# Attention inner loop: four per-chunk step lists replaced by one per-pair order, with transposes, projections and score rows moved across chunk boundaries

A Trainium2 kernel in raw Bass, reviewed for correctness before it was run.

## The reference

~~~python
import numpy as np
import jax
import jax.numpy as jnp
def _softmax(x, axis=-1):
    return jax.nn.softmax(x, axis=axis)
def _gelu(x):
    return jax.nn.gelu(x, approximate=True)
def _silu(x):
    return jax.nn.silu(x)
def _sigmoid(x):
    return jax.nn.sigmoid(x)
def _layernorm(x, axis=-1, eps=1e-05):
    m = jnp.mean(x, axis=axis, keepdims=True)
    v = jnp.var(x, axis=axis, keepdims=True)
    return (x - m) / jnp.sqrt(v + eps)
def _scatter_add(tgt, idx, src, axis=0):
    return tgt.at[idx].add(src)
def _segment_sum(src, seg, n):
    return jax.ops.segment_sum(src, seg, n)
kernel_name = 'mk_seq_preln_d1_jaxref_r8_ea5418'
def setup_inputs(seed: int=0):
    np.random.seed(seed)
    _w = jnp.asarray
    def _L0_attn_setup():
        import jax, jax.numpy as jnp
        import numpy as np
        key = jax.random.key(seed)
        ks = jax.random.split(key, 5)
        B, S, D = (1, 512, 256)
        H, Dh = (16, 128)
        scale = 1.0 / np.sqrt(D).astype(np.float32)
        return {'x': jax.random.normal(ks[0], (B, S, D), dtype=jnp.float32), 'W_K': jax.random.normal(ks[1], (H, Dh, D), dtype=jnp.float32) * scale, 'W_Q': jax.random.normal(ks[2], (H, Dh, D), dtype=jnp.float32) * scale, 'W_V': jax.random.normal(ks[3], (H, Dh, D), dtype=jnp.float32) * scale, 'W_O': jax.random.normal(ks[4], (D, H * Dh), dtype=jnp.float32) * scale}
    _L0_attn_in = _L0_attn_setup()
    def _L0_ffn_setup():
        import jax, jax.numpy as jnp
        import numpy as np
        E = 32
        G = 8
        TOPK_GROUP = 4
        K = 8
        SCALE = 2.5
        H = 256
        I = 128
        SI = 256
        def _route(x, router_weight, bias):
            T = x.shape[0]
            logits = jnp.einsum('th,eh->te', x.astype(jnp.float32), router_weight.astype(jnp.float32))
            scores = jax.nn.sigmoid(logits)
            sc = scores + bias
            grp = sc.reshape(T, G, E // G)
            group_scores = jax.lax.top_k(grp, 2)[0].sum(-1)
            gidx = jax.lax.top_k(group_scores, TOPK_GROUP)[1]
            gmask = jnp.zeros((T, G), sc.dtype).at[jnp.arange(T)[:, None], gidx].set(1.0)
            smask = jnp.repeat(gmask, E // G, axis=1)
            sc_masked = jnp.where(smask > 0, sc, 0.0)
            topk_idx = jax.lax.top_k(sc_masked, K)[1]
            topk_w = jnp.take_along_axis(scores, topk_idx, axis=1)
            topk_w = topk_w / (topk_w.sum(-1, keepdims=True) + 1e-20)
            topk_w = topk_w * SCALE
            return (topk_idx, topk_w)
        key = jax.random.key(seed)
        ks = jax.random.split(key, 9)
        B, S = (2, 256)
        std = 0.02
        return {'hidden_states': jax.random.normal(ks[0], (B, S, H), jnp.float32), 'router_weight': jax.random.normal(ks[1], (E, H), jnp.float32) * std, 'e_score_correction_bias': jnp.zeros((E,), jnp.float32), 'gate_proj': jax.random.normal(ks[2], (E, I, H), jnp.float32) * std, 'up_proj': jax.random.normal(ks[3], (E, I, H), jnp.float32) * std, 'down_proj': jax.random.normal(ks[4], (E, H, I), jnp.float32) * std, 'shared_gate': jax.random.normal(ks[5], (SI, H), jnp.float32) * std, 'shared_up': jax.random.normal(ks[6], (SI, H), jnp.float32) * std, 'shared_down': jax.random.normal(ks[7], (H, SI), jnp.float32) * std}
    _L0_ffn_in = _L0_ffn_setup()
    _d = {'L0_attn_x': _L0_attn_in['x'], 'L0_attn_W_K': _L0_attn_in['W_K'], 'L0_attn_W_Q': _L0_attn_in['W_Q'], 'L0_attn_W_V': _L0_attn_in['W_V'], 'L0_attn_W_O': _L0_attn_in['W_O'], 'L0_ffn_router_weight': _L0_ffn_in['router_weight'], 'L0_ffn_e_score_correction_bias': _L0_ffn_in['e_score_correction_bias'], 'L0_ffn_gate_proj': _L0_ffn_in['gate_proj'], 'L0_ffn_up_proj': _L0_ffn_in['up_proj'], 'L0_ffn_down_proj': _L0_ffn_in['down_proj'], 'L0_ffn_shared_gate': _L0_ffn_in['shared_gate'], 'L0_ffn_shared_up': _L0_ffn_in['shared_up'], 'L0_ffn_shared_down': _L0_ffn_in['shared_down']}
    _x0 = _d['L0_attn_x']
    _d['L0_attn_x'] = jax.random.normal(jax.random.fold_in(jax.random.key(seed), 1), (2, 1024, 256), dtype=_x0.dtype)
    del _x0
    return _d
def reference(L0_attn_x, L0_attn_W_K, L0_attn_W_Q, L0_attn_W_V, L0_attn_W_O, L0_ffn_router_weight, L0_ffn_e_score_correction_bias, L0_ffn_gate_proj, L0_ffn_up_proj, L0_ffn_down_proj, L0_ffn_shared_gate, L0_ffn_shared_up, L0_ffn_shared_down):
    def _L0_attn_ref(x, W_K, W_Q, W_V, W_O):
        import jax, jax.numpy as jnp
        import numpy as np
        b, pos, d_model = x.shape
        d_head = W_K.shape[1]
        k = jnp.einsum('ihd,bpd->biph', W_K, x)
        q = jnp.einsum('ihd,bpd->biph', W_Q, x)
        v = jnp.einsum('ihd,bpd->biph', W_V, x)
        scores = jnp.einsum('biph,biqh->biqp', k, q)
        mask = jnp.tril(jnp.ones((pos, pos), dtype=x.dtype))
        masked = scores * mask - jnp.float32(10000000000.0) * (1.0 - mask)
        attn = jax.nn.softmax(masked / jnp.sqrt(jnp.float32(d_head)), axis=-1)
        z = jnp.einsum('biqp,biph->biqh', attn, v)
        z_flat = jnp.transpose(z, (0, 2, 1, 3)).reshape(b, pos, -1)
        out = jnp.einsum('df,bqf->bqd', W_O, z_flat)
        return out
    def _L0_ffn_ref(hidden_states, router_weight, e_score_correction_bias, gate_proj, up_proj, down_proj, shared_gate, shared_up, shared_down):
        import jax, jax.numpy as jnp
        import numpy as np
        E = 32
        G = 8
        TOPK_GROUP = 4
        K = 8
        SCALE = 2.5
        H = 256
        I = 128
        SI = 256
        def _route(x, router_weight, bias):
            T = x.shape[0]
            logits = jnp.einsum('th,eh->te', x.astype(jnp.float32), router_weight.astype(jnp.float32))
            scores = jax.nn.sigmoid(logits)
            sc = scores + bias
            grp = sc.reshape(T, G, E // G)
            group_scores = jax.lax.top_k(grp, 2)[0].sum(-1)
            gidx = jax.lax.top_k(group_scores, TOPK_GROUP)[1]
            gmask = jnp.zeros((T, G), sc.dtype).at[jnp.arange(T)[:, None], gidx].set(1.0)
            smask = jnp.repeat(gmask, E // G, axis=1)
            sc_masked = jnp.where(smask > 0, sc, 0.0)
            topk_idx = jax.lax.top_k(sc_masked, K)[1]
            topk_w = jnp.take_along_axis(scores, topk_idx, axis=1)
            topk_w = topk_w / (topk_w.sum(-1, keepdims=True) + 1e-20)
            topk_w = topk_w * SCALE
            return (topk_idx, topk_w)
        B, S, Hd = hidden_states.shape
        x = hidden_states.reshape(-1, Hd)
        T = x.shape[0]
        topk_idx, topk_w = _route(x, router_weight, e_score_correction_bias)
        topk_w = topk_w.astype(x.dtype)
        coeff = jnp.zeros((T, E), x.dtype).at[jnp.arange(T)[:, None], topk_idx].add(topk_w)
        def body(acc, ws):
            g, u, d, c = ws
            h = jax.nn.silu(x @ g.T) * (x @ u.T)
            return (acc + c[:, None] * (h @ d.T), None)
        out, _ = jax.lax.scan(body, jnp.zeros_like(x), (gate_proj, up_proj, down_proj, coeff.T))
        shared = jax.nn.silu(x @ shared_gate.T) * (x @ shared_up.T) @ shared_down.T
        return (out + shared).reshape(B, S, Hd)
    x = L0_attn_x
    x = x + _L0_attn_ref(_layernorm(x, axis=-1), L0_attn_W_K, L0_attn_W_Q, L0_attn_W_V, L0_attn_W_O)
    x = x + _L0_ffn_ref(_layernorm(x, axis=-1), L0_ffn_router_weight, L0_ffn_e_score_correction_bias, L0_ffn_gate_proj, L0_ffn_up_proj, L0_ffn_down_proj, L0_ffn_shared_gate, L0_ffn_shared_up, L0_ffn_shared_down)
    return x
_drawn_inputs = setup_inputs
def setup_inputs(seed=0):
    import zlib
    import numpy as np
    out = dict(_drawn_inputs(seed))
    spreads = {'L0_ffn_e_score_correction_bias': (0.0, 0.8)}
    factors = {'L0_ffn_router_weight': 8.0,
     'L0_ffn_gate_proj': 5.846,
     'L0_ffn_up_proj': 5.78,
     'L0_ffn_down_proj': 5.789,
     'L0_ffn_shared_gate': 3.684,
     'L0_ffn_shared_up': 3.647,
     'L0_ffn_shared_down': 3.64}
    for name, (base, spread) in spreads.items():
        noise = np.random.default_rng([zlib.crc32(name.encode()), seed]).standard_normal(out[name].shape)
        drawn = base * np.exp(spread * noise) if base else spread * noise
        out[name] = jnp.asarray(drawn.astype(out[name].dtype))
    for name, factor in factors.items():
        out[name] = (out[name] * factor).astype(out[name].dtype)
    return out
~~~

## The kernel before

This version passed the check below.

Parts that the change does not touch are left out, as marked.

~~~python
import concourse.bass as bass
import numpy as np
from concourse import mybir
from contextlib import ExitStack
F32 = mybir.dt.float32
F32R = mybir.dt.float32r
BF16 = mybir.dt.bfloat16
ALU = mybir.AluOpType
ACT = mybir.ActivationFunctionType
AX = mybir.AxisListType
P = 128
B, S, D = 2, 1024, 256
H, DH = 16, 128
E, I, SI = 32, 128, 256
G, TOPG, TOPK = 8, 4, 8
SCALE = 2.5
EPS = 1e-5
MASKED = -1.0e30
NEVER = -3.0e38
ND = D // P
NT = S // P
NQ = 512
NC = S // NQ
BC = NQ // P
PAIRS = H // 2
NORM_OWN = 3 * NT + 5
EX = E + SI // I
STEPS = [
    "X X T0 T1 X V0 T2 V1 R0 T3 V2 X V3 R1 R2 W0 R3 W1",
    "X T0 T1 X V0 T2 V1 T3 V2 R0 T4 V3 T5 V4 R1 T6 V5 T7 V6 R2 V7 R3 W0 W1",
    "X T0 T1 X V0 T2 V1 R0 T3 V2 X V3 R1 R2 W0 R3 W1",
    "X T0 T1 X V0 T2 V1 T3 V2 R0 T4 V3 T5 V4 R1 T6 V5 T7 V6 R2 V7 R3 X W0 W1",
]
STEPS = [[(word[0], int(word[1:] or 0)) for word in step.split()] for step in STEPS]
PROJ = [(1, "q", 0), (1, "k", 0), (1, "q", 1), (1, "k", 1),
        (0, "q", 0), (0, "k", 0), (0, "q", 1), (0, "k", 1)] + [(None, "v", n) for n in range(NT // 2)]
X_OWN = 4
ROWS = 2 * NT
TRS = 2 * (BC + NT)
BANKED = TRS + 2 * 2 * NC
def layer(nc, x, w_a, w_b, w_o, router, bias, experts, out):
    with ExitStack() as ctx:
        def dram(name, shape):
            return nc.dram_tensor(name, shape, F32, kind="Internal").ap()
        coeff_dram = [dram(f"coeff_{b}", [EX, S]) for b in range(B)]
        acc = ctx.enter_context(nc.sbuf_tensor("acc", [P, B * NT, D], F32))
        xT_hi = ctx.enter_context(nc.sbuf_tensor("xT_hi", [P, ND, B * S], F32R))
        xT_lo = ctx.enter_context(nc.sbuf_tensor("xT_lo", [P, ND, B * S], F32R))
        ident = ctx.enter_context(nc.sbuf_tensor("ident", [P, P], F32))
        with ExitStack() as part:
            attention(nc, part, x, w_a, w_b, w_o, acc, xT_hi, xT_lo, ident)
        with ExitStack() as part:
            mixture(nc, part, router, bias, experts, coeff_dram, acc, xT_hi, xT_lo, ident, out)
def flat(t):
    return t[:, :, :].rearrange("p a b -> p (a b)")
def norm_scratch(sb):
    return dict(stats=sb("stats", [P, NT, 6], F32), mv=sb("mv", [P, NT, 2], F32),
                std=sb("std", [P, NT], F32), inv=sb("inv", [P, NT], F32),
                tmp=sb("tmp", [P, NT], F32), var=sb("var", [P, NT], F32))
def norm_vector(dve, b, acc, xn, n, s_own, own, s_std_in, s_std_out, n_std):
    for t in range(NT):
        dve.bn_stats(n["stats"][:, t, :], acc[:, b * NT + t, :]).then_inc(s_own, 1)
    own += NT
    dve.wait_ge(s_own, own)
    for t in range(NT):
        dve.bn_aggr(n["mv"][:, t, :], n["stats"][:, t, :]).then_inc(s_own, 1)
    own += NT
    dve.wait_ge(s_own, own)
    dve.tensor_scalar(n["var"][:, :], n["mv"][:, :, 1], EPS, None, ALU.add).then_inc(s_std_in, 1)
    dve.wait_ge(s_std_out, n_std)
    dve.reciprocal(n["inv"][:, :], n["std"][:, :]).then_inc(s_own, 1)
    own += 1
    dve.wait_ge(s_own, own)
    dve.tensor_tensor(n["tmp"][:, :], n["inv"][:, :], n["inv"][:, :], ALU.mult).then_inc(s_own, 1)
    own += 1
    dve.wait_ge(s_own, own)
    dve.tensor_tensor(n["std"][:, :], n["tmp"][:, :], n["var"][:, :], ALU.mult).then_inc(s_own, 1)
    own += 1
    dve.wait_ge(s_own, own)
    dve.tensor_scalar(n["tmp"][:, :], n["std"][:, :], -0.5, 1.5, ALU.mult, ALU.add).then_inc(s_own, 1)
    own += 1
    dve.wait_ge(s_own, own)
    dve.tensor_tensor(n["var"][:, :], n["inv"][:, :], n["tmp"][:, :], ALU.mult).then_inc(s_own, 1)
    own += 1
    dve.wait_ge(s_own, own)
    for t in range(NT):
        last = dve.tensor_scalar(xn[:, t, :], acc[:, b * NT + t, :], n["mv"][:, t, 0:1],
                                 n["var"][:, t:t + 1], ALU.subtract, ALU.mult)
        last.then_inc(s_own, 1)
    own += NT
    return own
def attention(nc, ctx, x, w_a, w_b, w_o, acc, xT_hi, xT_lo, ident):
    def sb(name, shape, dt):
        return ctx.enter_context(nc.sbuf_tensor("at_" + name, shape, dt))
    def ps(name, shape):
        return ctx.enter_context(nc.psum_tensor("at_" + name, shape, F32))
    def sem(name):
        return ctx.enter_context(nc.semaphore("at_" + name))
# ... lines 99 to 114 left out
    prob = [sb(f"prob{c}", [P, BC, NQ * (c + 1)], F32) for c in range(NC)]
    pT_hi = [sb(f"pT_hi{n}", [P, NQ], F32R) for n in range(3)]
    pT_lo = [sb(f"pT_lo{n}", [P, NQ], F32R) for n in range(3)]
    pL_hi, pL_lo = sb("pL_hi", [P, 2 * P], F32R), sb("pL_lo", [P, 2 * P], F32R)
    z_hi, z_lo = sb("z_hi", [P, NQ], F32R), sb("z_lo", [P, NQ], F32R)
    zero = sb("zero", [P, 1], F32)
    neg_max = sb("neg_max", [P, NT], F32)
    row_sum = sb("row_sum", [P, NC, BC], F32)
    inv_sum = sb("inv_sum", [P, NC, BC], F32)
    ps_s = [ps(f"ps_s{n}", [P, S]) for n in range(2)]
    ps_t = [ps(f"ps_t{n}", [P, NQ]) for n in range(2)]
    ps_z = ps("ps_z", [P, NQ])
    ps_x = ps("ps_x", [P, NQ])
    s_load = [sem(f"load{b}") for b in range(B)]
    s_raw_a, s_raw_b = sem("raw_a"), sem("raw_b")
    s_raw_o = [sem(f"raw_o{a}") for a in range(2)]
    s_const = sem("const")
    s_own = sem("own")
    s_std_in, s_std_out = sem("std_in"), sem("std_out")
    s_xt, s_xt_hi, s_xt_lo = sem("xt"), sem("xt_hi"), sem("xt_lo")
    s_a, s_b, s_v1 = sem("split_a"), sem("split_b"), sem("split_v1")
    s_o = [sem(f"split_o{a}") for a in range(2)]
    s_pool = sem("pool_hi")
    s_scores, s_max, s_exp = sem("scores"), sem("max"), sem("exp")
    s_bank, s_hi, s_bank_free = sem("bank"), sem("pT_hi"), sem("bank_free")
    s_pv = sem("pv")
    s_x, s_x_hi, s_x_free = sem("x"), sem("x_hi"), sem("x_free")
    s_z_hi, s_z_lo = sem("z_hi"), sem("z_lo")
    s_inv = sem("inv_sum")
    EXP0, BANK0, PV0, X0 = 2, 2, 3, 1
    NX = len(PROJ)
    XT = 2 * B * NC
    block = ctx.enter_context(nc.Block())
    def walk(k):
        t0 = [0, BC, BC + NT, 2 * BC + NT][k]
        m0 = t0 + 2 * k
        x_0 = sum(sum(kind == "X" for kind, _ in STEPS[j]) for j in range(k))
        m, n_x = m0, x_0
        for kind, n in STEPS[k]:
            if kind == "T":
                yield kind, n, m
                m += 1
            elif kind == "V":
                yield kind, n, t0 + n
            elif kind == "W":
                yield kind, n, m
                m += 1
            elif kind == "X":
                yield kind, n_x, None
                n_x += 1
            else:
                yield kind, n, None
    def first_t(k):
        return [0, BC, BC + NT, 2 * BC + NT][k]
    def bank_use(k, n):
        return next(m for kind, i, m in walk(k) if kind == "T" and i == n)
    def next_chunk(k):
        return ((k + 1) // 2) % 2, (k + 1) % 2, k == 3
    def width(r):
        return P * (r + 1)
    @block.sync
    def _(sp):
        def load(b):
            sp.dma_start(acc[:, b * NT:(b + 1) * NT, :],
                         x[b].rearrange("(t p) d -> p t d", p=P)).then_inc(s_load[b], 16)
        load(0)
        sp.dma_start(raw_a[:, :], w_a[0]).then_inc(s_raw_a, 16)
        sp.dma_start(raw_b[:, :], w_b[0]).then_inc(s_raw_b, 16)
        sp.dma_start(raw_o[0][:, :], w_o[0]).then_inc(s_raw_o[0], 16)
        load(1)
        def pair(p, now, then):
            sp.wait_ge(s_a, p + 1)
            if then is not None:
                sp.dma_start(raw_a[:, :], w_a[then]).then_inc(s_raw_a, 16)
            sp.wait_ge(s_o[1], p + 1)
            sp.dma_start(raw_o[1][:, :], w_o[now * 2 + 1]).then_inc(s_raw_o[1], 16)
            sp.wait_ge(s_b, p + 1)
            if then is not None:
                sp.dma_start(raw_b[:, :], w_b[then]).then_inc(s_raw_b, 16)
            sp.wait_ge(s_o[0], p + 1)
            if then is not None:
                sp.dma_start(raw_o[0][:, :], w_o[then * 2]).then_inc(s_raw_o[0], 16)
        for b in range(B):
            with sp.Fori(0, PAIRS - 1) as i:
                pair(b * PAIRS + i, i, i + 1)
            pair(b * PAIRS + PAIRS - 1, PAIRS - 1, 0 if b == 0 else None)
    @block.gpsimd
    def _(pool):
        pool.memset(ident[:, :], 0.0).then_inc(s_const, 1)
        pool.memset(ident_bf[:, :], 0.0).then_inc(s_const, 1)
        pool.memset(causal[:, :], 0.0).then_inc(s_const, 1)
        pool.memset(pL_hi[:, 0:P].bitcast(F32), 0.0).then_inc(s_const, 1)
        pool.memset(pL_lo[:, 0:P].bitcast(F32), 0.0).then_inc(s_const, 1)
        pool.memset(zero[:, :], 0.0).then_inc(s_const, 1)
        pool.wait_ge(s_const, 6)
# ... lines 210 to 212 left out
        pool.affine_select(out=causal[:, :], in_=causal[:, :], compare_op=ALU.is_ge, fill=MASKED,
                           base=0, pattern=[[-1, P]], channel_multiplier=1).then_inc(s_const, 1)
        def split(hi, lo, raw, count, done):
            pool.tensor_tensor(hi, raw, zero[:, 0:1].to_broadcast([P, raw.shape[-1]]),
                               ALU.add).then_inc(s_pool, 1)
            pool.wait_ge(s_pool, count + 1)
            pool.tensor_tensor(lo, raw, hi.bitcast(F32), ALU.subtract).then_inc(done, 1)
        pool.sem_inc(s_o[1], 1)
        pool.wait_ge(s_raw_a, 16)
        split(a_hi[:, :], a_lo[:, :], raw_a[:, :], 0, s_a)
        pool.wait_ge(s_raw_b, 16)
        split(b_hi[:, :], b_lo[:, :], raw_b[:, :], 1, s_b)
        pool.wait_ge(s_raw_o[0], 16)
        split(o_hi[0][:, :], o_lo[0][:, :], raw_o[0][:, :], 2, s_o[0])
        def pair(p, then):
            n = 5 * p + 3
            if then:
                pool.wait_ge(s_raw_a, 16 * p + 32)
                pool.wait_ge(s_x, p * NX + NX - X_OWN)
                split(a_hi[:, :], a_lo[:, :], raw_a[:, :], n, s_a)
            pool.wait_ge(s_x_free, X0 + p * NX + NX - X_OWN)
            pool.wait_ge(s_pv, PV0 + p * TRS)
            split(flat(v_hi[1]), flat(v_lo[1]), flat(v_raw), n + 1 if then else n, s_v1)
            pool.wait_ge(s_raw_o[1], 16 * p + 16)
            pool.wait_ge(s_bank, p * BANKED + 1)
            split(o_hi[1][:, :], o_lo[1][:, :], raw_o[1][:, :], n + 2 if then else n + 1, s_o[1])
            if then:
                pool.wait_ge(s_raw_b, 16 * p + 32)
                pool.wait_ge(s_x, p * NX + NX)
                split(b_hi[:, :], b_lo[:, :], raw_b[:, :], n + 3, s_b)
                pool.wait_ge(s_raw_o[0], 16 * p + 32)
                pool.wait_ge(s_pv, PV0 + p * TRS + first_t(2) + 1)
                split(o_hi[0][:, :], o_lo[0][:, :], raw_o[0][:, :], n + 4, s_o[0])
        for b in range(B):
            with pool.Fori(0, PAIRS - 1) as i:
                pair(b * PAIRS + i, True)
            pair(b * PAIRS + PAIRS - 1, b == 0)
    @block.tensor
    def _(pe):
        pe.sem_inc(s_pv, PV0)
        pe.wait_ge(s_const, 9)
        for b in range(B):
            for d in range(ND):
                for c in range(NC):
                    n = (b * ND + d) * NC + c
                    if n >= 2:
                        pe.wait_ge(s_xt_lo, n - 1)
                    pe.wait_ge(s_own, (b + 1) * NORM_OWN)
                    for t in range(BC):
                        last = pe.transpose(ps_t[n % 2][:, t * P:(t + 1) * P],
                                            xn[:, c * BC + t, d * P:(d + 1) * P], ident[:, :])
                    last.then_inc(s_xt, 1)
        pe.wait_ge(s_xt_lo, XT)
        def three(out, w_hi, w_lo, m_hi, m_lo, start, stop):
            pe.matmul(out, w_hi, m_hi, start=start, stop=False)
            pe.matmul(out, w_hi, m_lo, start=False, stop=False)
            return pe.matmul(out, w_lo, m_hi, start=False, stop=stop)
        def project(b, n, x_use, weights):
            a, what, part = PROJ[n]
            pe.wait_ge(s_x_free, X0 + x_use)
            if a == 1:
                pe.wait_ge(s_b, weights)
                w_hi, w_lo = b_hi, b_lo
            else:
                pe.wait_ge(s_a, weights)
                w_hi, w_lo = a_hi, a_lo
            if what == "v":
                for j in range(2):
                    t = b * S + (2 * part + j) * P
                    for d in range(ND):
                        m = slice(512 + d * 2 * DH, 512 + (d + 1) * 2 * DH)
                        last = three(ps_x[:, j * 2 * DH:(j + 1) * 2 * DH],
                                     xT_hi[:, d, t:t + P], xT_lo[:, d, t:t + P],
                                     w_hi[:, m], w_lo[:, m], d == 0, d == ND - 1)
            else:
                at = 0 if what == "q" else ND * DH
                t = b * S + part * NQ
                for d in range(ND):
                    w = slice(at + d * DH, at + (d + 1) * DH)
                    last = three(ps_x[:, :], w_hi[:, w], w_lo[:, w], xT_hi[:, d, t:t + NQ],
                                 xT_lo[:, d, t:t + NQ], d == 0, d == ND - 1)
            last.then_inc(s_x, 1)
        def scores(a, r, row, x_need):
            pe.wait_ge(s_exp, row + EXP0 - 1)
            pe.wait_ge(s_x_free, X0 + x_need)
            q = slice(r * P, (r + 1) * P)
            dst = ps_s[r % 2]
            for k0 in range(0, width(r), NQ):
                k1 = max(min(width(r), k0 + NQ), k0 + 2 * P)
                diagonal = r * P < k1 and r * P >= k0
                last = three(dst[:, k0:k1], q_hi[a][:, q], q_lo[a][:, q], k_hi[a][:, k0:k1],
                             k_lo[a][:, k0:k1], True, not diagonal)
                if diagonal:
                    last = pe.matmul(dst[:, r * P:(r + 1) * P], ident_bf[:, :], causal[:, :],
                                     start=False, stop=True)
            last.then_inc(s_scores, 1)
        def transpose(c, n, bank, use, rows):
            pe.wait_ge(s_bank_free, use + BANK0 - 1)
            pe.wait_ge(s_exp, rows + EXP0)
            for j in range(max(n - c * BC, 0), BC):
                last = pe.transpose(bank[:, j * P:(j + 1) * P],
                                    prob[c][:, j, n * P:(n + 1) * P], ident[:, :])
            last.then_inc(s_bank, 1)
        def times_v(a, c, n, t, t_use):
            pe.wait_ge(s_bank_free, t_use + BANK0 + 1)
            diag = max(n - c * BC, 0)
            if diag == BC - 1:
                m_hi, m_lo, q0 = pL_hi[:, :], pL_lo[:, :], (BC - 2) * P
            else:
                q0 = diag * P
                m_hi, m_lo = pT_hi[t % 3][:, q0:], pT_lo[t % 3][:, q0:]
            three(ps_z[:, q0:], v_hi[a][:, n, :], v_lo[a][:, n, :], m_hi, m_lo, n == 0,
                  n == (c + 1) * BC - 1).then_inc(s_pv, 1)
        def project_out(a, n, bank, use, chunk, weights):
            pe.wait_ge(s_bank_free, use + BANK0 - 1)
            pe.wait_ge(s_z_lo, chunk)
            pe.wait_ge(s_o[a], weights)
            for j in range(2):
                q = slice((2 * n + j) * P, (2 * n + j + 1) * P)
                last = three(bank[:, j * D:(j + 1) * D], z_hi[:, q], z_lo[:, q],
                             o_hi[a][:, :], o_lo[a][:, :], True, True)
            last.then_inc(s_bank, 1)
        def pair(b, p, then):
            for k in range(4):
                a, c = k // 2, k % 2
                na, nc_, is_next = next_chunk(k)
                for kind, n, m in walk(k):
                    if kind == "X":
                        own = n < X_OWN
                        if not own and then is None:
                            continue
                        project(b if own else then, n, NX - X_OWN + p * NX + n,
                                p + 1 if own else p + 2)
                    elif kind == "R":
                        if is_next and then is None:
                            continue
                        r = nc_ * BC + n
                        need = p * NX + NX - X_OWN + (X_OWN + 4 if is_next else (X_OWN if na else 0))
                        scores(na, r, (p + 1) * ROWS + r if is_next else p * ROWS + na * NT + r, need)
                    elif kind == "T":
                        transpose(c, n, ps_t[m % 2], p * BANKED + m, p * ROWS + a * NT + (c + 1) * BC)
                    elif kind == "V":
                        if a == 1 and n == 0:
                            pe.wait_ge(s_v1, p + 1)
                        times_v(a, c, n, m, p * BANKED + bank_use(k, n))
                    else:
                        project_out(a, n, ps_t[m % 2], p * BANKED + m, p * 4 + k + 1, p + 1 if a == 0 else p + 2)
        for n in range(X_OWN, NX):
            project(0, n, n - X_OWN, 1)
        for r in range(BC):
            scores(0, r, r, NX - X_OWN)
        for b in range(B):
            with pe.Fori(0, PAIRS - 1) as i:
                pair(b, b * PAIRS + i, b)
            pair(b, b * PAIRS + PAIRS - 1, 1 if b == 0 else None)
    @block.scalar
    def _(act):
        act.sem_inc(s_exp, EXP0)
        for b in range(B):
            act.wait_ge(s_std_in, b + 1)
            act.activation(n_["std"][:, :], n_["var"][:, :], ACT.Sqrt).then_inc(s_std_out, 1)
            for d in range(ND):
                for c in range(NC):
                    n = (b * ND + d) * NC + c
                    act.wait_ge(s_xt, n + 1)
                    act.activation(xT_hi[:, d, b * S + c * NQ:b * S + (c + 1) * NQ],
                                   ps_t[n % 2][:, :], ACT.Copy).then_inc(s_xt_hi, 1)
        def project(n, x_use):
            a, what, part = PROJ[n]
            act.wait_ge(s_x, x_use + 1)
            if what == "v":
                src = ps_x[:, :].rearrange("p (t a h) -> p a t h", t=2, a=2)
                t = slice(2 * part, 2 * part + 2)
                act.activation(v_raw[:, t, :], src[:, 1], ACT.Copy)
                act.activation(v_hi[0][:, t, :], src[:, 0], ACT.Copy).then_inc(s_x_hi, 1)
            elif what == "q":
                act.activation(q_hi[a][:, part * NQ:(part + 1) * NQ], ps_x[:, :], ACT.Copy,
                               scale=DH ** -0.5).then_inc(s_x_hi, 1)
            else:
                act.activation(k_hi[a][:, part * NQ:(part + 1) * NQ], ps_x[:, :],
                               ACT.Copy).then_inc(s_x_hi, 1)
        def exponentials(r, row):
            act.wait_ge(s_max, row + 1)
            c, j = r // BC, r % BC
            act.activation(prob[c][:, j, 0:width(r)], ps_s[r % 2][:, 0:width(r)], ACT.Exp,
                           bias=neg_max[:, r:r + 1],
                           accum_out=row_sum[:, c, j:j + 1]).then_inc(s_exp, 1)
        def pair(p, then):
            for k in range(4):
                a, c = k // 2, k % 2
                na, nc_, is_next = next_chunk(k)
                for kind, n, m in walk(k):
                    if kind == "X":
                        if n >= X_OWN and not then:
                            continue
                        project(n, NX - X_OWN + p * NX + n)
                    elif kind == "R":
                        if is_next and not then:
                            continue
                        r = nc_ * BC + n
                        exponentials(r, (p + 1) * ROWS + r if is_next else p * ROWS + na * NT + r)
                    elif kind == "T":
                        t = first_t(k) + n
                        act.wait_ge(s_bank, p * BANKED + m + 1)
                        act.wait_ge(s_pv, p * TRS + t + PV0 - 2)
                        j = max(n - c * BC, 0)
                        dst = pL_hi[:, P:] if j == BC - 1 else pT_hi[t % 3][:, j * P:]
                        act.activation(dst, ps_t[m % 2][:, j * P:], ACT.Copy).then_inc(s_hi, 1)
                    elif kind == "V" and n == (c + 1) * BC - 1:
                        act.wait_ge(s_pv, p * TRS + m + PV0 + 1)
                        act.activation(z_hi[:, :], ps_z[:, :], ACT.Copy).then_inc(s_z_hi, 1)
        for n in range(X_OWN, NX):
            project(n, n - X_OWN)
        for r in range(BC):
            exponentials(r, r)
        for b in range(B):
            with act.Fori(0, PAIRS - 1) as i:
                pair(b * PAIRS + i, True)
            pair(b * PAIRS + PAIRS - 1, b == 0)
    @block.vector
    def _(dve):
        dve.sem_inc(s_bank_free, BANK0)
        dve.sem_inc(s_x_free, X0)
        own = 0
        for b in range(B):
            dve.wait_ge(s_load[b], 16)
            if b > 0:
                dve.wait_ge(s_xt, b * ND * NC)
            own = norm_vector(dve, b, acc, xn, n_, s_own, own, s_std_in, s_std_out, b + 1)
            for d in range(ND):
                for c in range(NC):
                    n = (b * ND + d) * NC + c
                    at = slice(b * S + c * NQ, b * S + (c + 1) * NQ)
                    dve.wait_ge(s_xt_hi, n + 1)
                    dve.tensor_tensor(xT_lo[:, d, at], ps_t[n % 2][:, :],
                                      xT_hi[:, d, at].bitcast(F32), ALU.subtract).then_inc(s_xt_lo, 1)
        def project(n, x_use):
            a, what, part = PROJ[n]
            dve.wait_ge(s_x_hi, x_use + 1)
            if what == "v":
                src = ps_x[:, :].rearrange("p (t a h) -> p a t h", t=2, a=2)
                t = slice(2 * part, 2 * part + 2)
                dve.tensor_tensor(v_lo[0][:, t, :], src[:, 0], v_hi[0][:, t, :].bitcast(F32),
                                  ALU.subtract).then_inc(s_x_free, 1)
            elif what == "q":
                at = slice(part * NQ, (part + 1) * NQ)
                dve.scalar_tensor_tensor(q_lo[a][:, at], ps_x[:, :], DH ** -0.5,
                                         q_hi[a][:, at].bitcast(F32), ALU.mult,
                                         ALU.subtract).then_inc(s_x_free, 1)
            else:
                at = slice(part * NQ, (part + 1) * NQ)
                dve.tensor_tensor(k_lo[a][:, at], ps_x[:, :], k_hi[a][:, at].bitcast(F32),
                                  ALU.subtract).then_inc(s_x_free, 1)
        def maximum(r, row):
            dve.wait_ge(s_scores, row + 1)
            dve.tensor_reduce(neg_max[:, r:r + 1], ps_s[r % 2][:, 0:width(r)], AX.X, ALU.max,
                              negate=True).then_inc(s_max, 1)
        def pair(b, p, then):
            for k in range(4):
                a, c = k // 2, k % 2
                na, nc_, is_next = next_chunk(k)
                for kind, n, m in walk(k):
                    if kind == "X":
                        if n >= X_OWN and not then:
                            continue
                        project(n, NX - X_OWN + p * NX + n)
                    elif kind == "R":
                        if is_next and not then:
                            continue
                        r = nc_ * BC + n
                        maximum(r, (p + 1) * ROWS + r if is_next else p * ROWS + na * NT + r)
                    elif kind == "T":
                        t = first_t(k) + n
                        j = max(n - c * BC, 0)
                        last_block = j == BC - 1
                        hi = pL_hi[:, P:] if last_block else pT_hi[t % 3][:, j * P:]
                        lo = pL_lo[:, P:] if last_block else pT_lo[t % 3][:, j * P:]
                        dve.wait_ge(s_hi, p * TRS + t + 1)
                        dve.tensor_tensor(lo, ps_t[m % 2][:, j * P:], hi.bitcast(F32),
                                          ALU.subtract).then_inc(s_bank_free, 1)
                        if n == 0:
                            dve.reciprocal(inv_sum[:, c, :], row_sum[:, c, :]).then_inc(s_inv, 1)
                    elif kind == "V" and n == (c + 1) * BC - 1:
                        dve.wait_ge(s_z_hi, p * 4 + k + 1)
                        dve.tensor_tensor(z_lo[:, :], ps_z[:, :], z_hi[:, :].bitcast(F32),
                                          ALU.subtract).then_inc(s_z_lo, 1)
                    elif kind == "W":
                        dve.wait_ge(s_bank, p * BANKED + m + 1)
                        dve.wait_ge(s_inv, p * 4 + k + 1)
                        for j in range(2):
                            q = 2 * n + j
                            to = acc[:, b * NT + c * BC + q, :]
                            last = dve.scalar_tensor_tensor(
                                to, ps_t[m % 2][:, j * D:(j + 1) * D], inv_sum[:, c, q:q + 1],
                                to, ALU.mult, ALU.add)
                        last.then_inc(s_bank_free, 1)
        for n in range(X_OWN, NX):
            project(n, n - X_OWN)
        for r in range(BC):
            maximum(r, r)
        for b in range(B):
            with dve.Fori(0, PAIRS - 1) as i:
                pair(b, b * PAIRS + i, True)
            pair(b, b * PAIRS + PAIRS - 1, b == 0)
def mixture(nc, ctx, router, bias, experts, coeff_dram, acc, xT_hi, xT_lo, ident, out):
    def sb(name, shape, dt=F32):
        return ctx.enter_context(nc.sbuf_tensor("mx_" + name, shape, dt))
    def sem(name):
        return ctx.enter_context(nc.semaphore("mx_" + name))
    n_ = norm_scratch(sb)
    xn = sb("xn", [P, NT, D])
    rw = sb("router", [P, ND, E])
    bias_bc = sb("bias", [P, E])
    earlier = sb("earlier", [P, G, G])
# ... lines 527 to 537 left out
    EW = 2 * ND * I + D
    GU = 2 * ND * I
# ... lines 540 to 548 left out
    HB = 4
# ... lines 550 to 554 left out
    ps_gu = [[ctx.enter_context(nc.psum_tensor(f"mx_gu{n}{m}", [P, NQ], F32)) for m in range(2)]
             for n in range(2)]
    ps_o = [[ctx.enter_context(nc.psum_tensor(f"mx_o{c}{d}", [P, NQ], F32)) for d in range(ND)]
# ... lines 558 to 560 left out
    s_co_in = [sem(f"co_in{n}") for n in range(2)]
    s_own, s_route = sem("own"), sem("route")
    s_std_in, s_std_out = sem("std_in"), sem("std_out")
    s_xt, s_xt_hi, s_xt_lo = sem("xt"), sem("xt_hi"), sem("xt_lo")
# ... lines 565 to 571 left out
    UNITS = EX * NC
    BODIES = EX // 2
    BU = 2 * NC
# ... lines 575 to 593 left out
    def _(pool):
# ... lines 595 to 602 left out
        pool.sem_inc(s_dn_w, 2)
        def split(hi, lo, src, count, done):
            pool.tensor_tensor(hi, src, zero[:, 0:1].to_broadcast([P, src.shape[-1]]),
                               ALU.add).then_inc(s_pool, 1)
            pool.wait_ge(s_pool, count + 1)
            pool.tensor_tensor(lo, src, hi.bitcast(F32), ALU.subtract).then_inc(done, 1)
        for b in range(B):
            with pool.Fori(0, BODIES) as i:
                for n in range(2):
                    e = b * EX + i * 2 + n
                    pool.wait_ge(s_raw[n], 16 * (b * BODIES + i) + 16)
                    pool.wait_ge(s_gu, e * NC + GU0 - 2)
                    split(gu_hi[n][:, :], gu_lo[n][:, :], raw[n][:, 0:GU], 2 * e, s_gu_w)
                    pool.wait_ge(s_dn, e * NC + DN0 - 2)
                    split(dn_hi[n][:, :], dn_lo[n][:, :], raw[n][:, GU:], 2 * e + 1, s_dn_w)
    @block.tensor
    def _(pe):
# ... lines 620 to 623 left out
        for b in range(B):
# ... lines 625 to 635 left out
            for t in range(NT):
                at = slice(b * S + t * P, b * S + (t + 1) * P)
                for d in range(ND):
                    pe.matmul(ps_o[b][0][:, t * E:(t + 1) * E], xT_hi[:, d, at].bitcast(F32),
                              rw[:, d, :], start=d == 0, stop=False)
                    last = pe.matmul(ps_o[b][0][:, t * E:(t + 1) * E], xT_lo[:, d, at].bitcast(F32),
                                     rw[:, d, :], start=False, stop=d == ND - 1)
            last.then_inc(s_logit, 1)
# ... lines 644 to 649 left out
        def three(out_, w_hi, w_lo, m_hi, m_lo, start, stop):
            pe.matmul(out_, w_hi, m_hi, start=start, stop=False)
            pe.matmul(out_, w_hi, m_lo, start=False, stop=False)
            return pe.matmul(out_, w_lo, m_hi, start=False, stop=stop)
        def gate_up(b, n, c, u, e):
            pe.wait_ge(s_gu_free, u + GUF0 - 1)
# ... lines 656 to 705 left out
    def _(act):
        for b in range(B):
            act.wait_ge(s_std_in, b + 1)
            act.activation(n_["std"][:, :], n_["var"][:, :], ACT.Sqrt).then_inc(s_std_out, 1)
            for d in range(ND):
                for c in range(NC):
                    n = (b * ND + d) * NC + c
                    act.wait_ge(s_xt, n + 1)
                    act.activation(xT_hi[:, d, b * S + c * NQ:b * S + (c + 1) * NQ],
                                   ps_gu[n % 2][0][:, :], ACT.Copy).then_inc(s_xt_hi, 1)
            act.wait_ge(s_logit, b + 1)
            act.activation(score[:, :, :].rearrange("p t e -> p (t e)"), ps_o[b][0][:, 0:NT * E],
                           ACT.Sigmoid).then_inc(s_score, 1)
            act.wait_ge(s_coT, b + 1)
            act.activation(coT[:, :, :].rearrange("p j t -> p (j t)"), ps_o[b][1][:, 0:2 * P],
                           ACT.Copy).then_inc(s_coT_sb, 1)
            act.wait_ge(s_coT_sb, b + 1)
            for j in range(4):
# ... lines 724 to 726 left out
        def high(c_slot, n, u):
            act.wait_ge(s_h, u + 1 + 2 * NC)
            act.wait_ge(s_dn, u + 1)
            act.activation(h_hi[c_slot][:, :], h[n][:, :], ACT.Copy).then_inc(s_h_hi, 1)
        def unit(slot, u, first=False):
            act.wait_ge(s_gu, u + 1 + GU0)
# ... lines 733 to 737 left out
        for b in range(B):
# ... lines 739 to 748 left out
            for c in range(NC):
                act.activation(oT[:, 0, c * NQ:(c + 1) * NQ], ps_o[c][0][:, :],
                               ACT.Copy).then_inc(s_oT_act, 1)
            act.wait_ge(s_final, (b + 1) * 2 * NC)
            act.dma_start(out[b].rearrange("(t p) d -> p t d", p=P),
                          acc[:, b * NT:(b + 1) * NT, :]).then_inc(s_out, 16)
        act.wait_ge(s_out, 16 * B)
    @block.vector
    def _(dve):
# ... lines 758 to 760 left out
        routed = 0
        def step(ins):
            nonlocal routed
            routed += 1
# ... lines 765 to 768 left out
        for b in range(B):
# ... lines 770 to 772 left out
            for d in range(ND):
                for c in range(NC):
# ... lines 775 to 777 left out
                    dve.tensor_tensor(xT_lo[:, d, at], ps_gu[n % 2][0][:, :],
                                      xT_hi[:, d, at].bitcast(F32), ALU.subtract).then_inc(s_xt_lo, 1)
            dve.wait_ge(s_score, b + 1)
            step(dve.tensor_tensor(biased[:, :, :], score[:, :, :],
# ... lines 782 to 820 left out
            dve.tensor_tensor(coeff[:, :, :], taken[:, :, :],
                              inv_total[:, :].unsqueeze(2).to_broadcast([P, NT, E]),
                              ALU.mult).then_inc(s_coeff, 1)
        def low(slot, u):
            dve.wait_ge(s_h_hi, u + 1)
            dve.tensor_tensor(h_lo[slot][:, :], h[slot % 2][:, :], h_hi[slot][:, :].bitcast(F32),
                              ALU.subtract).then_inc(s_h_lo, 1)
        def unit(slot, u, e_of, first=False):
            k = slot % 2
            dve.wait_ge(s_silu, u + 1)
            dve.tensor_tensor(gated[k][:, :], sg[k][:, :], ps_gu[k][1][:, :],
                              ALU.mult).then_inc(s_gu_free, 1)
            if not first:
                low((slot - 1) % HB, u - 1)
# ... lines 835 to 837 left out
            dve.tensor_tensor(h[k][:, :], gated[k][:, :], co[n][:, k * NQ:(k + 1) * NQ],
                              ALU.mult).then_inc(s_h, 1)
        unit(0, 0, 0, True)
        unit(1, 1, 0)
        for b in range(B):
# ... lines 843 to 855 left out
            for c in range(NC):
                for half in range(2):
                    t = b * NT + c * BC + half * 2
                    dve.wait_ge(s_oT_ps, b * 2 * NC + 2 * c + half + 1)
                    to = acc[:, t:t + 2, :].rearrange("p t d -> p (t d)")
                    dve.tensor_tensor(to, ps_o[c][half][:, :], to, ALU.add).then_inc(s_final, 1)
def kernel(**inputs):
    import concourse.bacc as bacc
# ... lines 864 to 892 left out
    args = [nc.dram_tensor(k, v.shape, mybir.dt.from_np(v.dtype), kind="ExternalInput").ap()
            for k, v in arrays.items()]
    out = nc.dram_tensor("out_dram", (B, S, D), F32, kind="ExternalOutput").ap()
# ... lines 896 to 899 left out
~~~

## The change

The attention part of the kernel drives PE, ACT and DVE from one shared list of steps for each pair of heads. This version replaces the four per-chunk lists with a single flat `ORDER`, so that transposes of the next chunk can start before the current chunk's value products and output projection are finished. Projections are spread over the whole pair to keep the tensor engine fed. The R1 and R3 score rows now wait only up to the two projections of the half they read, through `[0, 2, X_OWN, X_OWN + 2][k]`.

~~~diff
--- before.py
+++ after.py
@@ -24,15 +24,18 @@
 BC = NQ // P
 PAIRS = H // 2
 NORM_OWN = 3 * NT + 5
 EX = E + SI // I
-STEPS = [
-    "X X T0 T1 X V0 T2 V1 R0 T3 V2 X V3 R1 R2 W0 R3 W1",
-    "X T0 T1 X V0 T2 V1 T3 V2 R0 T4 V3 T5 V4 R1 T6 V5 T7 V6 R2 V7 R3 W0 W1",
-    "X T0 T1 X V0 T2 V1 R0 T3 V2 X V3 R1 R2 W0 R3 W1",
-    "X T0 T1 X V0 T2 V1 T3 V2 R0 T4 V3 T5 V4 R1 T6 V5 T7 V6 R2 V7 R3 X W0 W1",
-]
-STEPS = [[(word[0], int(word[1:] or 0)) for word in step.split()] for step in STEPS]
+ORDER = """
+T0.0 T0.1 R0.0 X V0.0 V0.1 T0.2 T0.3 R0.1 X V0.2 V0.3 R0.2 R0.3 W0.0 W0.1
+X T1.0 T1.1 R1.0 R1.1 X T1.2 V1.0 T1.3 V1.1 R1.2 V1.2 T1.4 T1.5 R1.3 V1.3
+T1.6 V1.4 T1.7 X V1.5 T2.0 V1.6 T2.1 V1.7 X T2.2 R2.0 R2.1 W1.0 W1.1 V2.0
+V2.1 T2.3 X V2.2 V2.3 R2.2 R2.3 W2.0 W2.1 X T3.0 T3.1 R3.0 X V3.0 V3.1
+T3.2 T3.3 X T3.4 V3.2 T3.5 R3.1 V3.3 T3.6 V3.4 T3.7 R3.2 V3.5 V3.6 V3.7 X
+R3.3 W3.0 W3.1 X
+"""
+ORDER = [(w[0], *(int(i) for i in w[1:].split("."))) if w != "X" else ("X", 0, 0)
+         for w in ORDER.split()]
 PROJ = [(1, "q", 0), (1, "k", 0), (1, "q", 1), (1, "k", 1),
         (0, "q", 0), (0, "k", 0), (0, "q", 1), (0, "k", 1)] + [(None, "v", n) for n in range(NT // 2)]
 X_OWN = 4
 ROWS = 2 * NT
@@ -144,31 +147,26 @@
     EXP0, BANK0, PV0, X0 = 2, 2, 3, 1
     NX = len(PROJ)
     XT = 2 * B * NC
     block = ctx.enter_context(nc.Block())
-    def walk(k):
-        t0 = [0, BC, BC + NT, 2 * BC + NT][k]
-        m0 = t0 + 2 * k
-        x_0 = sum(sum(kind == "X" for kind, _ in STEPS[j]) for j in range(k))
-        m, n_x = m0, x_0
-        for kind, n in STEPS[k]:
-            if kind == "T":
-                yield kind, n, m
-                m += 1
+    def walk():
+        t = v = bank = n_x = 0
+        for kind, k, n in ORDER:
+            if kind in "TW":
+                yield kind, k, n, bank
+                bank += 1
             elif kind == "V":
-                yield kind, n, t0 + n
-            elif kind == "W":
-                yield kind, n, m
-                m += 1
+                yield kind, k, n, v
+                v += 1
             elif kind == "X":
-                yield kind, n_x, None
+                yield kind, k, n_x, n_x
                 n_x += 1
             else:
-                yield kind, n, None
-    def first_t(k):
-        return [0, BC, BC + NT, 2 * BC + NT][k]
+                yield kind, k, n, None
+    def t_count(k, n):
+        return [0, BC, BC + NT, 2 * BC + NT][k] + n
     def bank_use(k, n):
-        return next(m for kind, i, m in walk(k) if kind == "T" and i == n)
+        return next(m for kind, *at, m in walk() if kind == "T" and at == [k, n])
     def next_chunk(k):
         return ((k + 1) // 2) % 2, (k + 1) % 2, k == 3
     def width(r):
         return P * (r + 1)
@@ -240,9 +238,9 @@
                 pool.wait_ge(s_raw_b, 16 * p + 32)
                 pool.wait_ge(s_x, p * NX + NX)
                 split(b_hi[:, :], b_lo[:, :], raw_b[:, :], n + 3, s_b)
                 pool.wait_ge(s_raw_o[0], 16 * p + 32)
-                pool.wait_ge(s_pv, PV0 + p * TRS + first_t(2) + 1)
+                pool.wait_ge(s_pv, PV0 + p * TRS + t_count(2, 0) + 1)
                 split(o_hi[0][:, :], o_lo[0][:, :], raw_o[0][:, :], n + 4, s_o[0])
         for b in range(B):
             with pool.Fori(0, PAIRS - 1) as i:
                 pair(b * PAIRS + i, True)
@@ -332,32 +330,31 @@
                 last = three(bank[:, j * D:(j + 1) * D], z_hi[:, q], z_lo[:, q],
                              o_hi[a][:, :], o_lo[a][:, :], True, True)
             last.then_inc(s_bank, 1)
         def pair(b, p, then):
-            for k in range(4):
+            for kind, k, n, m in walk():
                 a, c = k // 2, k % 2
                 na, nc_, is_next = next_chunk(k)
-                for kind, n, m in walk(k):
-                    if kind == "X":
-                        own = n < X_OWN
-                        if not own and then is None:
-                            continue
-                        project(b if own else then, n, NX - X_OWN + p * NX + n,
-                                p + 1 if own else p + 2)
-                    elif kind == "R":
-                        if is_next and then is None:
-                            continue
-                        r = nc_ * BC + n
-                        need = p * NX + NX - X_OWN + (X_OWN + 4 if is_next else (X_OWN if na else 0))
-                        scores(na, r, (p + 1) * ROWS + r if is_next else p * ROWS + na * NT + r, need)
-                    elif kind == "T":
-                        transpose(c, n, ps_t[m % 2], p * BANKED + m, p * ROWS + a * NT + (c + 1) * BC)
-                    elif kind == "V":
-                        if a == 1 and n == 0:
-                            pe.wait_ge(s_v1, p + 1)
-                        times_v(a, c, n, m, p * BANKED + bank_use(k, n))
-                    else:
-                        project_out(a, n, ps_t[m % 2], p * BANKED + m, p * 4 + k + 1, p + 1 if a == 0 else p + 2)
+                if kind == "X":
+                    own = n < X_OWN
+                    if not own and then is None:
+                        continue
+                    project(b if own else then, n, NX - X_OWN + p * NX + n,
+                            p + 1 if own else p + 2)
+                elif kind == "R":
+                    if is_next and then is None:
+                        continue
+                    r = nc_ * BC + n
+                    need = NX - X_OWN + p * NX + [0, 2, X_OWN, X_OWN + 2][k]
+                    scores(na, r, (p + 1) * ROWS + r if is_next else p * ROWS + na * NT + r, need)
+                elif kind == "T":
+                    transpose(c, n, ps_t[m % 2], p * BANKED + m, p * ROWS + a * NT + (c + 1) * BC)
+                elif kind == "V":
+                    if a == 1 and n == 0:
+                        pe.wait_ge(s_v1, p + 1)
+                    times_v(a, c, n, m, p * BANKED + bank_use(k, n))
+                else:
+                    project_out(a, n, ps_t[m % 2], p * BANKED + m, p * 4 + k + 1, p + 1 if a == 0 else p + 2)
         for n in range(X_OWN, NX):
             project(0, n, n - X_OWN, 1)
         for r in range(BC):
             scores(0, r, r, NX - X_OWN)
@@ -397,31 +394,30 @@
             act.activation(prob[c][:, j, 0:width(r)], ps_s[r % 2][:, 0:width(r)], ACT.Exp,
                            bias=neg_max[:, r:r + 1],
                            accum_out=row_sum[:, c, j:j + 1]).then_inc(s_exp, 1)
         def pair(p, then):
-            for k in range(4):
+            for kind, k, n, m in walk():
                 a, c = k // 2, k % 2
                 na, nc_, is_next = next_chunk(k)
-                for kind, n, m in walk(k):
-                    if kind == "X":
-                        if n >= X_OWN and not then:
-                            continue
-                        project(n, NX - X_OWN + p * NX + n)
-                    elif kind == "R":
-                        if is_next and not then:
-                            continue
-                        r = nc_ * BC + n
-                        exponentials(r, (p + 1) * ROWS + r if is_next else p * ROWS + na * NT + r)
-                    elif kind == "T":
-                        t = first_t(k) + n
-                        act.wait_ge(s_bank, p * BANKED + m + 1)
-                        act.wait_ge(s_pv, p * TRS + t + PV0 - 2)
-                        j = max(n - c * BC, 0)
-                        dst = pL_hi[:, P:] if j == BC - 1 else pT_hi[t % 3][:, j * P:]
-                        act.activation(dst, ps_t[m % 2][:, j * P:], ACT.Copy).then_inc(s_hi, 1)
-                    elif kind == "V" and n == (c + 1) * BC - 1:
-                        act.wait_ge(s_pv, p * TRS + m + PV0 + 1)
-                        act.activation(z_hi[:, :], ps_z[:, :], ACT.Copy).then_inc(s_z_hi, 1)
+                if kind == "X":
+                    if n >= X_OWN and not then:
+                        continue
+                    project(n, NX - X_OWN + p * NX + n)
+                elif kind == "R":
+                    if is_next and not then:
+                        continue
+                    r = nc_ * BC + n
+                    exponentials(r, (p + 1) * ROWS + r if is_next else p * ROWS + na * NT + r)
+                elif kind == "T":
+                    t = t_count(k, n)
+                    act.wait_ge(s_bank, p * BANKED + m + 1)
+                    act.wait_ge(s_pv, p * TRS + t + PV0 - 2)
+                    j = max(n - c * BC, 0)
+                    dst = pL_hi[:, P:] if j == BC - 1 else pT_hi[t % 3][:, j * P:]
+                    act.activation(dst, ps_t[m % 2][:, j * P:], ACT.Copy).then_inc(s_hi, 1)
+                elif kind == "V" and n == (c + 1) * BC - 1:
+                    act.wait_ge(s_pv, p * TRS + m + PV0 + 1)
+                    act.activation(z_hi[:, :], ps_z[:, :], ACT.Copy).then_inc(s_z_hi, 1)
         for n in range(X_OWN, NX):
             project(n, n - X_OWN)
         for r in range(BC):
             exponentials(r, r)
@@ -467,46 +463,45 @@
             dve.wait_ge(s_scores, row + 1)
             dve.tensor_reduce(neg_max[:, r:r + 1], ps_s[r % 2][:, 0:width(r)], AX.X, ALU.max,
                               negate=True).then_inc(s_max, 1)
         def pair(b, p, then):
-            for k in range(4):
+            for kind, k, n, m in walk():
                 a, c = k // 2, k % 2
                 na, nc_, is_next = next_chunk(k)
-                for kind, n, m in walk(k):
-                    if kind == "X":
-                        if n >= X_OWN and not then:
-                            continue
-                        project(n, NX - X_OWN + p * NX + n)
-                    elif kind == "R":
-                        if is_next and not then:
-                            continue
-                        r = nc_ * BC + n
-                        maximum(r, (p + 1) * ROWS + r if is_next else p * ROWS + na * NT + r)
-                    elif kind == "T":
-                        t = first_t(k) + n
-                        j = max(n - c * BC, 0)
-                        last_block = j == BC - 1
-                        hi = pL_hi[:, P:] if last_block else pT_hi[t % 3][:, j * P:]
-                        lo = pL_lo[:, P:] if last_block else pT_lo[t % 3][:, j * P:]
-                        dve.wait_ge(s_hi, p * TRS + t + 1)
-                        dve.tensor_tensor(lo, ps_t[m % 2][:, j * P:], hi.bitcast(F32),
-                                          ALU.subtract).then_inc(s_bank_free, 1)
-                        if n == 0:
-                            dve.reciprocal(inv_sum[:, c, :], row_sum[:, c, :]).then_inc(s_inv, 1)
-                    elif kind == "V" and n == (c + 1) * BC - 1:
-                        dve.wait_ge(s_z_hi, p * 4 + k + 1)
-                        dve.tensor_tensor(z_lo[:, :], ps_z[:, :], z_hi[:, :].bitcast(F32),
-                                          ALU.subtract).then_inc(s_z_lo, 1)
-                    elif kind == "W":
-                        dve.wait_ge(s_bank, p * BANKED + m + 1)
-                        dve.wait_ge(s_inv, p * 4 + k + 1)
-                        for j in range(2):
-                            q = 2 * n + j
-                            to = acc[:, b * NT + c * BC + q, :]
-                            last = dve.scalar_tensor_tensor(
-                                to, ps_t[m % 2][:, j * D:(j + 1) * D], inv_sum[:, c, q:q + 1],
-                                to, ALU.mult, ALU.add)
-                        last.then_inc(s_bank_free, 1)
+                if kind == "X":
+                    if n >= X_OWN and not then:
+                        continue
+                    project(n, NX - X_OWN + p * NX + n)
+                elif kind == "R":
+                    if is_next and not then:
+                        continue
+                    r = nc_ * BC + n
+                    maximum(r, (p + 1) * ROWS + r if is_next else p * ROWS + na * NT + r)
+                elif kind == "T":
+                    t = t_count(k, n)
+                    j = max(n - c * BC, 0)
+                    last_block = j == BC - 1
+                    hi = pL_hi[:, P:] if last_block else pT_hi[t % 3][:, j * P:]
+                    lo = pL_lo[:, P:] if last_block else pT_lo[t % 3][:, j * P:]
+                    dve.wait_ge(s_hi, p * TRS + t + 1)
+                    dve.tensor_tensor(lo, ps_t[m % 2][:, j * P:], hi.bitcast(F32),
+                                      ALU.subtract).then_inc(s_bank_free, 1)
+                    if n == 0:
+                        dve.reciprocal(inv_sum[:, c, :], row_sum[:, c, :]).then_inc(s_inv, 1)
+                elif kind == "V" and n == (c + 1) * BC - 1:
+                    dve.wait_ge(s_z_hi, p * 4 + k + 1)
+                    dve.tensor_tensor(z_lo[:, :], ps_z[:, :], z_hi[:, :].bitcast(F32),
+                                      ALU.subtract).then_inc(s_z_lo, 1)
+                elif kind == "W":
+                    dve.wait_ge(s_bank, p * BANKED + m + 1)
+                    dve.wait_ge(s_inv, p * 4 + k + 1)
+                    for j in range(2):
+                        q = 2 * n + j
+                        to = acc[:, b * NT + c * BC + q, :]
+                        last = dve.scalar_tensor_tensor(
+                            to, ps_t[m % 2][:, j * D:(j + 1) * D], inv_sum[:, c, q:q + 1],
+                            to, ALU.mult, ALU.add)
+                    last.then_inc(s_bank_free, 1)
         for n in range(X_OWN, NX):
             project(n, n - X_OWN)
         for r in range(BC):
             maximum(r, r)
~~~

## The check

The check is the build for the chip, then a run in the instruction-level simulator with its race detector on. The run must end, and the outputs must be finite and agree with the reference within bounds. The ways it can end:

A. it passes
B. a data race: two accesses to the same memory (SBUF, PSUM or DRAM) that nothing orders, a PSUM bank conflict among them
C. a semaphore race: a wait that different increments can meet, or an increment or clear that is not ordered with a wait and can change what the wait sees
D. deadlock or hang: instructions wait on each other for ever, whether the build finds the cycle, the simulator stops, or the run times out
E. NaN or inf turns up in an output or on the way
F. wrong values: finite, but they differ from the reference by more than the check allows
G. a read of memory that was never written or still holds another tile's data, or an access out of bounds
H. the build refuses the kernel: no space, an operand or instruction that the hardware rules do not allow, or a check of the builder such as low-precision accumulation
I. the chip stops the program with an error

## The review, before the run

**Counts.** `ORDER` holds 24 T, 24 V, 8 W, 16 R and 12 X. These match `TRS`=24, `BANKED`=32, `ROWS`=16 and `NX`=12. Within each kind the (k, n) order is ascending. So the running `v`, the running `bank` and `t_count(k, n)` agree on all engines, and `t % 3` names the same slot for ACT, DVE and PE.

**Transposed-probability slots.** ACT waits for `s_pv >= p*TRS + t + PV0 - 2`, so T t needs V0..V(t-3) finished.
- All are earlier in the list, so there is no cycle.
- The single `pL` buffer is written at t=3, 11, 15 and 23. T15 needs 13 products done, which includes V11, the last reader. The other reuses within the pair have more slack.

**`ps_z`, one bank.** V(k+1,0) restarts it, and only the `s_z_lo` wait in W(k) protects the DVE read. W0 precedes V1.0, W1.1 stands directly before V2.0, W2 precedes V3.0, and W3 precedes the next pair. T2.0 to T2.2 run early but touch only `ps_t`. The single `z_hi`/`z_lo` pair is safe by the same order.

**`ps_t`.** Use m waits until use m-2 is freed. PE and DVE walk T and W in the same order, so `use + BANK0 - 1` is exact.

**`prob`, one buffer per chunk.** R1 writes `prob[0]` after T0.3, R2 writes `prob[1]` after T1.7, R3 writes `prob[0]` after T2.3, and R0 comes after the previous T3.7. Each exponential waits through `s_max` and `s_scores` on PE work behind those transposes. Every T's `s_exp` target is reached by R steps earlier in the list.

**Relaxed score waits.** This is the place that deserves least trust.
- R1 reads head 1, queries and keys 0..511, which are x0 and x1; +2 covers both.
- R2 needs x0..x3; +4.
- R3 reads rows 0..3 of the next pair's head 0, which are x4 and x5; +6. The widened `k0 + 2 * P` still stays inside 512.
- R0 waits for all twelve projections of the previous pair.
- x3 may write `k_hi[1][:, 512:]` while R1.2 reads columns below 512. The bytes are disjoint.
- Overwrites: x5 to x7 come after R0.3, the last reader of head 0; x0 to x3 come after the previous R2.3.

**Values.** x8 overwrites `v_raw` and `v_hi[0]`. V2.0, which waits for `s_v1 >= p + 1`, and V1.7 both come before x8 on PE. The GpSimd read and the head-0 products are therefore finished.

**Weights.**
- The `o_hi[0]` split waits for `t_count(2, 0) + 1` = 13 products, that is V2.0, which follows W1.1.
- The `o_hi[1]` split waits for the first transpose of the pair, after the previous W3.1.
- The `a` split waits for x11 of the previous pair and the `b` split for x3 of this one. x4 and the next x0 wait for those splits.

**Statistics.** T2.0 rewrites `inv_sum[:, 0]` before W1, but W1 reads `inv_sum[:, 1]`, and W0 is done. `s_inv` is already past W1's target, but its increments come from DVE in order. `row_sum[:, 0]` is rewritten by R1 after T0.0's reciprocal and by R3 after T2.0's. `neg_max` rows are protected by the `s_exp` wait in `scores`.

**Deadlock.** Every PE wait names ACT or DVE work at an earlier list position, or a split whose own waits lie earlier. ACT and DVE waits name the same or an earlier position. In the last pair all three engines skip x4..x11 and R3, and nothing later waits for them.

**Build and numerics.** The parsing and the `*at` comparison with `[k, n]` are correct. No shape, dtype or accumulation order changes, and PSUM use stays at eight banks.

Chances: A 91%, B 3%, C 1%, D 2%, E 0.5%, F 1%, G 0.5%, H 0.7%, I 0.3%.

Forecast: A.

## The result

The version passed the check.

## Why

The run shows that this order builds, ends and agrees with the reference with the race detector on. The reasons below come from reading the code. No run with a part left out is shown, so every slip named here was not run.

**Counting.** `walk()` numbers V and bank uses by running counts, while ACT and DVE take slots from `t_count(k, n)`. The two agree because `ORDER` keeps T and V ascending in (k, n), with 24 of each, and T and W together make 32 = `BANKED`. Swapping two neighbouring V entries would make PE read another slot than ACT filled.

**Output bank `ps_z`.** V2.0 starts a new sum in the bank that ACT and DVE read for chunk 1. `times_v` waits only for the transposed block, through `s_bank_free` of T2.0. DVE does T2.0 before its `z_lo` subtraction at V1.7, so that wait does not cover the subtraction. The direct cover is `pe.wait_ge(s_z_lo, chunk)` in `project_out`, because W1.0 and W1.1 stand directly before V2.0. W1.1's bank wait, on T2.2, also falls after the subtraction in DVE's order. With V2.0 ahead of W1.0, PE could overwrite `ps_z` while it is being read.

**Transposes ahead of products.** ACT's T t waits for products up to V(t-3) through `p * TRS + t + PV0 - 2`. T1.6 is t=10 and needs V1.3, which is v=7 and comes just before it. PE can run ahead by two bank uses, so one place too early would be tolerated. Moving V1.3 to V1.5 behind T2.0 would not. T1.6 is use 12 and T2.0 is use 14. In PE's order T2.0 would then stand first and V1.3 behind it. T2.0 would wait for use 12 to be freed, which needs ACT's copy of T1.6, and that copy waits for V1.3.

**The new `need` table.** The old expression gave `X_OWN`, four projections, to the rows of head 1. In the new list x2 precedes R1.0 and x3 follows R1.1. R1.0 would stand first in PE's order and wait for x3 to be evacuated, while x3 stands behind it on PE: a deadlock. An entry below 4 is therefore required. The 2 is sufficient: these rows read queries and keys 0..511, made by x0 and x1. `project` already waits with `pe.wait_ge(s_x_free, X0 + x_use)`, so x2 cannot start before x1 is freed.

**Values carried across pairs.** x8 to x11 of one pair feed the products of the next (V0.* reads the tiles of x8 and x9, V1.* those of all four), and x11 is the last entry of the list. R0.0 and x0 come before V0.0, and both wait until all earlier projections are freed. `v_raw` is overwritten by x8, behind V2.0 with its `s_v1` wait, so GpSimd has read it.

**`prob`, `row_sum`, `inv_sum`.** R1 writes `prob[0]` after T0.3, and its exponential waits through `s_max` and `s_scores` on PE work behind that transpose. The reciprocal at T2.0 writes half 0 while the pending W1 reads half 1. W0, the last reader of half 0, is earlier in DVE's order, and waits show it complete: T1.1 waits on `s_bank_free` for W0.1, and DVE waits on `s_hi` for ACT's copy of T1.1 before it comes to T2.0.

**Weights.** `o_hi[0]` is replaced after V2.0, which follows W1.1. `b_hi` is replaced after x3, and `o_hi[1]` after the first transpose of the pair, which follows the previous W3.1.

The evidence does not settle whether the new order is faster, how close any wait came to binding, or whether other engine timings were tried. Lines left out above were not examined.

## On a chip

No chip run is shown. The ordering argument rests on the code and on increments attached to producing instructions, which the Trainium skill's page "PSUM — Partial Sum Buffer" says fire on completion; the same page warns that two engines in one bank and quadrant at once raise an error. The page "ScalarE: Activation LUTs" measures `exp` up to 165 ULP off, and nothing shown says whether the simulator evaluates the same tables; the change leaves that arithmetic as it was.

## The review in hindsight

The forecast was right. The deciding step was the `ps_z` paragraph: "only the `s_z_lo` wait in W(k) protects the DVE read", followed by placing each W before the next chunk's first V. The word "only" is too strong: W1.1's bank wait on T2.2, and at the other three boundaries the wait in `times_v` on the next chunk's first transpose, also come after the subtraction in DVE's order. That is where the early transposes could have broken the kernel.

Two gaps are real though harmless. The review called the relaxed score waits the place that "deserves least trust" and checked that the smaller numbers suffice. It did not ask whether the old number could have stayed. With x3 behind R1.0, the old `X_OWN` would have stopped PE, so the relaxation for R1 was forced. The one for R3 was not, since x4 to x7 all precede R3.0. It also did not see that the `ps_x` wait in `project` already covers x0 and x1 before R1.0.

For the values it checked only the overwriting by x8 ("x8 overwrites `v_raw` and `v_hi[0]`"). It did not say that the next pair's products see x8 to x11 complete, although x11 moved to the end of the list. Its own line "R0 waits for all twelve projections of the previous pair" supplies the reason, since R0.0 stands ahead of V0.0; x0 waits for the same. In the same way "x5 to x7 come after R0.3" leaves out x4, whose queries were last read by the previous R3.3.

## What to carry to other kernels

When a step list shared by several engines is reordered, first check that each kind still appears in the order its running counts assume, because slots and wait targets come from those counts. Then find every single buffer whose only guard is a wait inside some other step, and check that this step still stands between the reader and the next writer. Recompute each wait target against the new positions: a target on work that now stands later on the waiting engine is a deadlock, and one that became smaller must still cover, together with the earlier waits on that engine, every byte read.
